# A change to a kernel

A Trainium2 kernel in raw Bass. Each change is traced through the code before it is run; then its result is given, and at the end why.

## The inputs

From the reference program:

~~~python
kernel_name = 'mk_hybrid_d1_jaxref_r8_ef65d2'
~~~

The reference program's inputs, by name, type and shape:

~~~text
L0_attn_a_x: float32 [4, 512, 128]
L0_attn_a_w_qkv: float32 [128, 384]
L0_attn_a_b_qkv: float32 [384]
L0_attn_a_w_proj: float32 [128, 128]
L0_attn_a_b_proj: float32 [128]
L0_attn_b_Wq: float32 [128, 128]
L0_attn_b_bq: float32 [128]
L0_attn_b_Wd: float32 [128, 32]
L0_attn_b_bd: float32 [32]
L0_attn_b_Wu: float32 [32, 256]
L0_attn_b_bu: float32 [256]
L0_attn_b_Wo: float32 [128, 128]
L0_attn_b_bo: float32 [128]
L0_ffn_wqkv: float32 [2, 128, 1536]
L0_ffn_q_scale: float32 [2, 64]
L0_ffn_k_scale: float32 [2, 64]
L0_ffn_wo: float32 [2, 512, 128]
L0_ffn_ln_g: float32 [2, 128]
L0_ffn_ln_b: float32 [2, 128]
L0_ffn_w1: float32 [2, 128, 682]
L0_ffn_b1: float32 [2, 682]
L0_ffn_w2: float32 [2, 341, 128]
L0_ffn_b2: float32 [2, 128]
~~~

## The kernel

This version passes the check below. Parts that the changes do not touch are left out, as marked.

~~~python
from contextlib import ExitStack
import numpy as np
import concourse.bass as bass
from concourse import mybir
F32 = mybir.dt.float32
F32R = mybir.dt.float32r
BF16 = mybir.dt.bfloat16
ACT = mybir.ActivationFunctionType
ALU = mybir.AluOpType
AX_X = mybir.AxisListType.X
P = 128
T = 512
NB = 2
BANKS = 8
HA, DA = 16, 8
# ... lines 16 to 21 left out
HW, DW, WIN = 8, 64, 64
PAIRS = HW // 2
TILES = T // P
LAYERS = 2
QK_SCALE = 8.0
HID = 341
# ... lines 28 to 43 left out
def constants():
# ... lines 45 to 52 left out
    half = np.arange(0, DW, 2, dtype=np.float32)
# ... lines 54 to 57 left out
    scale = base[None, :] ** ((t - T // 2) / np.float32(WIN // 2))[:, None]
    freqs, scale = (np.concatenate([a, a], -1) for a in (freqs, scale))
    cos, sin = np.cos(freqs), np.sin(freqs)
    sin = sin * np.where(np.arange(DW) < DW // 2, -1, 1)[None, :]
# ... lines 62 to 92 left out
def build(nc, a, out):
    x_d = a["L0_attn_a_x"]
    B = x_d.shape[0]
    with ExitStack() as top:
        def sb(name, shape, dt=F32, ctx=top):
            return ctx.enter_context(nc.sbuf_tensor(name, shape, dt))
        psum = top.enter_context(nc.psum_tensor("psum", [P, BANKS, T], F32))
        const = sb("const", [P, CONST_COLS])
        constb = sb("constb", [P, CONSTB_COLS], BF16)
        X = sb("X", [P, NB, T])
        Y = sb("Y", [P, NB, T])
        HH = sb("HH", [P, NB, T], F32R)
        HL = sb("HL", [P, NB, T], F32R)
        eps = sb("eps", [P, 1])
# ... lines 107 to 117 left out
        wo = sb("wo", [P, LAYERS, PAIRS, P])
        w1 = sb("w1", [P, LAYERS, 2 * HID])
        w2 = sb("w2", [P, LAYERS, 3, P])
        b1 = sb("b1", [P, LAYERS, 6])
        vecs = sb("vecs", [P, LAYERS, 3])
# ... lines 123 to 129 stand in the diff
        def cstb(name, lo=0, n=None):
            s, e = CONSTB[name]
            return constb[:, s + lo:e if n is None else s + lo + n]
        ident = cst("ident")
        def feed_forward_weights():
            pieces = []
# ... lines 136 to 143 stand in the diff
                    *((b1[0:w, layer, 3 * part + i:3 * part + i + 1],
                       row("L0_ffn_b1")[:, HID * part + lo:HID * part + lo + w].rearrange("a (p c) -> (a p) c", c=1))
                      for part in range(2) for i, (lo, w) in enumerate(HID_BLOCKS)),
                    (vecs[:, layer, 0:1], row("L0_ffn_ln_g").rearrange("a (p c) -> (a p) c", c=1)),
                    (vecs[:, layer, 1:2], row("L0_ffn_ln_b").rearrange("a (p c) -> (a p) c", c=1)),
                    (vecs[:, layer, 2:3], row("L0_ffn_b2").rearrange("a (p c) -> (a p) c", c=1)),
                ]
                for i, name in enumerate(("L0_ffn_q_scale", "L0_ffn_k_scale")):
# ... lines 152 to 154 left out
                    for half in range(2):
                        dst, src = at + 32 * half, 32 * (1 - half)
                        pieces.append((qks[:, 1, layer, dst:dst + 32], v[:, src:src + 32].to_broadcast([P, 32])))
            return pieces
        def wqkv_of(layer):
# ... lines 160 to 181 left out
        with block:
# ... lines 183 to 193 left out
            def _(sp):
                n = 0
                sp.dma_start(constb_f[:, :], a["constb"]).then_inc(s("tables"), 16)
                sp.wait_ge(s("minus"), 1)
                sp.dma_start(minus_ones[0], minus[:, :]).then_inc(s("loaded"), 16)
# ... lines 199 to 204 left out
                ):
                    sp.dma_start(dst, src).then_inc(s("loaded"), 16)
                    n += 16
                sp.wait_ge(s("loaded"), n)
# ... lines 209 to 215 stand in the diff
        g = Kept()
        g.psum, g.X, g.Y, g.eps, g.cst = psum, X, Y, eps, cst
        g.cstb, g.ident, g.x_d, g.wa, g.wpa = cstb, ident, x_d, wa, wpa
# ... lines 219 to 225 stand in the diff
            with ExitStack() as late:
                attention_a(nc, a, g, pair, late)
                feed_forward(nc, g, 0)
                attention_b(nc, g)
                feed_forward(nc, g, 1)
                store(nc, g, out, pair)
SHIFTED = [(slice(0, 64), slice(0, T), slice(0, T)), (slice(64, P), slice(1, T), slice(0, T - 1))]
def shift_high(nc, s, g, n, tag=""):
    for rows, to, of in SHIFTED:
        last = nc.vector.tensor_copy(g.HH[rows, n, to], g.Y[rows, n, of])
    last.then_inc(s(tag + "shift_high"), 1)
def shift_low(engine, wait_ge, s, g, n, tag="", one_at_a_time=False):
    wait_ge(s(tag + "shift_high"), 1)
    for i, (rows, to, of) in enumerate(SHIFTED):
        engine.tensor_tensor(g.HL[rows, n, to], g.Y[rows, n, of], g.HH[rows, n, to].bitcast(F32),
                             ALU.subtract).then_inc(s(tag + "shifted"), 1)
        if one_at_a_time:
            wait_ge(s(tag + "shifted"), i + 1)
def attention_a(nc, a, g, pair, late):
    psum, X, Y, ident = g.psum, g.X, g.Y, g.ident
    wa, wpa, bqk, bpa, x_d, parts_d = g.wa, g.wpa, g.bqk, g.bpa, g.x_d, g.parts_d
    OC = g.OC = late.enter_context(nc.sbuf_tensor("OC", [P, NB, 4, T], F32))
    with ExitStack() as ctx:
        def sb(name, shape, dt=F32):
            return ctx.enter_context(nc.sbuf_tensor(name, shape, dt))
# ... lines 251 to 254 left out
        def stack_up(sp, n, sem):
            for w, stack in ((0, QS), (1, KS)):
                slot = 0
                for first, last in RUNS:
# ... lines 259 to 261 left out
                    sp.dma_start(stack[DA * slot:DA * (slot + count), n, :, :], src).then_inc(sem, 16)
                    slot += count
            sp.dma_start(KS[GUARD_ROW:GUARD_ROW + 1, n, :, :], g.minus_ones).then_inc(sem, 16)
        with ExitStack() as prep:
# ... lines 266 to 276 left out
            with block:
# ... lines 278 to 287 left out
                def _(pool):
                    for i, stack in enumerate((QS, KS)):
                        rows = stack[64:P, :, :, :].rearrange("p n h t -> p (n h t)").bitcast(F32)
# ... lines 291 to 316 left out
                def _(act):
# ... lines 318 to 322 left out
                    for n in range(NB):
                        for w in range(2):
                            act.wait_ge(s("qk"), 2 * n + w + 1)
                            nc.scalar.activation(QF[:, n, w, :], psum[:, 4 * n + w, :], ACT.Identity,
                                                 bias=bqk[:, w:w + 1]).then_inc(s("qk_biased"), 1)
# ... lines 328 to 351 left out
                            nc.vector.tensor_copy(PRT[:, n, w, 1, :], R1[:, n, w, :]).then_inc(s("mid"), 1)
# ... lines 353 to 356 left out
        with ExitStack() as main:
            def sm(name, shape, dt=F32):
                return main.enter_context(nc.sbuf_tensor(name, shape, dt))
            PT = sm("PT", [P, 8, 4, T])
# ... lines 361 to 375 left out
            def bank(*use):
                return (0, 1, 7)[at[use] % 3]
# ... lines 378 to 383 left out
                    def take(*use):
                        if at[use] >= 3:
                            kind, i = ring[at[use] - 3]
                            pe.wait_ge(s("maxed" if kind == "tile" else "row_made"), i + 1)
                        return bank(*use)
# ... lines 389 to 506 left out
    g.wqkv_h = late.enter_context(nc.sbuf_tensor("wqkv_h", [P, LAYERS, 3 * T], F32R))
    g.wqkv_l = late.enter_context(nc.sbuf_tensor("wqkv_l", [P, LAYERS, 3 * T], F32R))
    with ExitStack() as tail:
# ... lines 510 to 512 left out
        RD = st("RD", [P, NB, 4, HA])
        OT = st("OT", [P, NB, 4, HA, DA])
        ON = st("ON", [P, NB, T])
# ... lines 516 to 595 left out
def variance_pe(nc, out, squared, mean):
    for t in range(4):
        last = nc.tensor.matmul(out[:, t:t + 1], squared[:, P * t:P * t + P], mean, start=True, stop=True)
    return last
def diagonals(nc, g, out, recip):
    return nc.vector.tensor_tensor(out, g.ident[:, None, :].to_broadcast([P, 4, P]),
                                   recip[:, :, None].to_broadcast([P, 4, P]), ALU.mult)
def norm_pe(nc, pe, s, g, b, tag=""):
    psum, X = g.psum, g.X
    for n in range(NB):
        pe.wait_ge(s(tag + "x_new"), n + 1)
        nc.tensor.matmul(psum[:, 4 * n, :], g.cst("center"), X[:, n, :], start=True, stop=True)\
          .then_inc(s(tag + "ln_centered"), 1)
    for n in range(NB):
        pe.wait_ge(s(tag + "ln_squared"), n + 1)
        variance_pe(nc, psum[:, 4 * n + 3, :], b["squared"][:, n, :], g.cst("mean")).then_inc(s(tag + "ln_var"), 1)
    for n in range(NB):
        pe.wait_ge(s(tag + "ln_diag"), n + 1)
        nc.tensor.matmul(psum[:, 4 * n + 1, :], g.cst("ones"), b["diag"][:, n, :, :].rearrange("p t c -> p (t c)"),
                         start=True, stop=True).then_inc(s(tag + "ln_spread"), 1)
def norm_act(nc, act, s, g, b, tag=""):
    psum, eps = g.psum, g.eps
    nc.scalar.preload_act_table_set(SQRT)
    for n in range(NB):
        act.wait_ge(s(tag + "ln_centered"), n + 1)
        nc.scalar.activation(b["squared"][:, n, :], psum[:, 4 * n, :], ACT.Square).then_inc(s(tag + "ln_squared"), 1)
# ... lines 622 to 625 left out
def norm_dve(nc, dve, s, g, b, dst, tag=""):
    psum = g.psum
    for n in range(NB):
        dve.wait_ge(s(tag + "ln_squared"), n + 1)
        nc.vector.tensor_copy(b["centered"][:, n, :], psum[:, 4 * n, :]).then_inc(s(tag + "ln_kept"), 1)
    for n in range(NB):
        dve.wait_ge(s(tag + "ln_sd"), n + 1)
        nc.vector.reciprocal(b["recip"][:, n, :], b["recip"][:, n, :]).then_inc(s(tag + "ln_recip"), 1)
        dve.wait_ge(s(tag + "ln_recip"), n + 1)
        diagonals(nc, g, b["diag"][:, n, :, :], b["recip"][:, n, :]).then_inc(s(tag + "ln_diag"), 1)
    for n in range(NB):
        dve.wait_ge(s(tag + "ln_kept"), n + 1)
        dve.wait_ge(s(tag + "ln_spread"), n + 1)
        nc.vector.tensor_tensor(dst[:, n, :], b["centered"][:, n, :], psum[:, 4 * n + 1, :], ALU.mult)\
          .then_inc(s(tag + "y_new"), 1)
def feed_forward_plan():
    tiles = LAYERS * NB * TILES
    plan = []
    def tile(k, *stages):
        if 0 <= k < tiles:
            plan.extend((stage, k) for stage in stages)
    def group(k, *stages):
        if k % TILES == TILES - 1 and 0 <= k < tiles:
# ... lines 649 to 667 stand in the diff
    HH, HL, wqkv_h, wqkv_l = g.HH, g.HL, g.wqkv_h, g.wqkv_l
    wo, w1, w2, b1, vecs = g.wo, g.w1, g.w2, g.b1, g.vecs
    GROUPS = LAYERS * NB
    TOTAL = GROUPS * TILES
    plan = feed_forward_plan()
    def place(k):
        return k // (NB * TILES), k // TILES % NB, k % TILES
    order = []
    for stage, i in plan:
        if stage == "project":
# ... lines 678 to 688 stand in the diff
        return at[kind, i] % BANKS
    FREED = {"q": ("sin_done", lambda i: 2 * i + 1), "k": ("sin_done", lambda i: 2 * i + 2),
# ... lines 691 to 699 stand in the diff
    with ExitStack() as ctx:
        def sb(name, shape, dt=F32):
# ... lines 702 to 724 stand in the diff
        s = Phase(nc, f"f{call}")
        block = nc.Block()
        with block:
            @block.sync
# ... lines 729 to 752 stand in the diff
                        k = i
# ... lines 754 to 784 stand in the diff
                    x = at[kind, i]
                    if x >= BANKS:
                        earlier, j = order[x - BANKS]
                        name, value = FREED[earlier]
                        pe.wait_ge(s(name), value(j))
                    return psum[:, x % BANKS, :]
                def project(k):
                    layer, n, t = place(k)
                    cols = slice(P * t, P * t + P)
                    if t == 0 and layer:
                        pe.wait_ge(s("shifted"), 2 * ((layer - 1) * NB + n) + 2)
# ... lines 796 to 799 left out
                    for w, kind in enumerate("qkv"):
                        dst = take(kind, k)
                        of = slice(T * w, T * w + T)
# ... lines 803 to 806 left out
                def turn(k):
                    pe.wait_ge(s("scaled"), k + 1)
                    for w, kind in enumerate(("turned_q", "turned_k")):
                        dst = take(kind, k)
# ... lines 811 to 814 left out
                def scores(k):
                    n, t = k // TILES, k % TILES
                    dst = [take("scores", 2 * k + w) for w in range(2)]
                    for w in range(2):
                        mask = cstb("mask_first" if t == 0 and w == 0 else "mask")
                        nc.tensor.matmul(dst[w].rearrange("p (c x) -> p c x", c=PAIRS), cstb("ident"),
                                         mask[:, None, :].to_broadcast([P, PAIRS, P]),
                                         start=True, stop=False, skip_group_check=True)
                    pe.wait_ge(s("qk_copied"), 2 * k + 2)
                    for turn_ in range(2):
                        for c in range(PAIRS):
                            for j in range(2):
                                w = (j + turn_) % 2
                                rows = slice(DW * j, DW * j + DW)
                                q = WIN * w
                                last = nc.tensor.matmul(
                                    dst[w][rows, P * c:P * c + P], QT[rows, k % 3, c, q:q + WIN],
                                    KT[rows, n % 2, c, P * t + q:P * t + q + P],
                                    start=False, stop=(c == PAIRS - 1), skip_group_check=True)
# ... lines 834 to 858 stand in the diff
                    elif stage == "turn":
                        turn(i)
                    elif stage == "scores":
                        scores(i)
                    elif stage == "turn_p":
# ... lines 864 to 869 stand in the diff
                        dst = take("wo", i)
                        for c in range(PAIRS):
                            last = nc.tensor.matmul(dst, wo[:, layer, c, :], OT[:, i % 2, c, :], start=(c == 0),
# ... lines 873 to 889 stand in the diff
                        for blk, (lo, w) in enumerate(HID_BLOCKS):
                            for kind, first in (("gate", HID), ("up", 0)):
                                nc.tensor.matmul(take(kind, 3 * i + blk)[0:w, :],
                                                 w1[:, layer, first + lo:first + lo + w],
                                                 mid[:, :], start=True, stop=True).then_inc(s(kind), 1)
                    elif stage == "w2":
                        layer = i // NB
                        dst = take("w2", i)
# ... lines 898 to 901 left out
                        last.then_inc(s("w2"), 1)
            @block.scalar
            def _(act):
                nc.scalar.preload_act_table_set(EXP_AND_LN)
                for stage, i in plan:
                    if stage == "project":
                        k = i
                        for w, kind in enumerate("qk"):
                            act.wait_ge(s("projected"), 3 * k + w + 1)
                            if k >= 2:
                                act.wait_ge(s("summed_squares"), k - 1)
# ... lines 913 to 922 stand in the diff
                        act.wait_ge(s("turned"), 2 * k + 1)
                        if k >= 3:
                            act.wait_ge(s("scores"), k - 2)
                        nc.scalar.activation(QT[:, k % 3, :, :],
                                             psum[:, bank("turned_q", k), :].rearrange("p (c x) -> p c x", c=PAIRS),
                                             ACT.Copy).then_inc(s("qk_copied"), 1)
                        act.wait_ge(s("turned"), 2 * k + 2)
                        nc.scalar.activation(KT[:, n % 2, :, WIN + P * t:WIN + P * t + P],
                                             psum[:, bank("turned_k", k), :].rearrange("p (c x) -> p c x", c=PAIRS),
                                             ACT.Copy).then_inc(s("qk_copied"), 1)
                    elif stage == "soften":
                        for u in (2 * i, 2 * i + 1):
                            act.wait_ge(s("maxed"), u + 1)
                            if u >= 4:
                                act.wait_ge(s("turned_p"), u - 3)
# ... lines 938 to 962 stand in the diff
                        act.wait_ge(s("raw"), 16)
                        nc.scalar.activation(wqkv_h[:, 1, cols], raw[:, cols], ACT.Copy).then_inc(s("weights_high"), 1)
                    elif stage == "center":
# ... lines 966 to 971 stand in the diff
                        for blk, (lo, w) in enumerate(HID_BLOCKS):
                            act.wait_ge(s("gate"), 3 * i + blk + 1)
                            nc.scalar.activation(gates[0:w, blk, :], psum[0:w, bank("gate", 3 * i + blk), :],
                                                 ACT.Gelu, bias=b1[0:w, layer, 3 + blk:4 + blk])\
                              .then_inc(s("gated"), 1)
                        nc.scalar.preload_act_table_set(EXP_AND_LN)
            @block.vector
            def _(dve):
                shift_high(nc, s, g, 1, "start_")
                for stage, i in plan:
                    if stage == "rope":
# ... lines 983 to 986 left out
                        for w, kind in enumerate("qk"):
                            dve.wait_ge(s("squared"), 2 * k + w + 1)
                            x = psum[:, bank(kind, k), :]
                            nc.vector.tensor_tensor(
                                A[:, k % 2, w, :].rearrange("p (h d) -> p h d", d=DW),
                                x.rearrange("p (h d) -> p h d", d=DW),
                                g.cos[:, layer, t, w, None, :].to_broadcast([P, HW, DW]), ALU.mult)
                            nc.vector.tensor_tensor(
                                BS[:, k % 2, w, :].rearrange("p (h s d) -> p h s d", s=2, d=DW // 2),
                                x.rearrange("p (h s d) -> p h s d", s=2, d=DW // 2)[:, :, ::-1, :],
# ... lines 997 to 1008 stand in the diff
                        for u in (2 * i, 2 * i + 1):
                            if u >= 4:
                                dve.wait_ge(s("exped"), u - 3)
# ... lines 1012 to 1049 stand in the diff
                          .then_inc(s("ln_done"), 1)
                    elif stage == "w1":
                        layer = i // NB
                        for blk, (lo, w) in enumerate(HID_BLOCKS):
                            dve.wait_ge(s("up"), 3 * i + blk + 1)
                            dve.wait_ge(s("gated"), 3 * i + blk + 1)
                            if i:
                                dve.wait_ge(s("w2"), i)
                            nc.vector.scalar_tensor_tensor(
                                out=hidden[0:w, blk, :], in0=psum[0:w, bank("up", 3 * i + blk), :],
                                scalar=b1[0:w, layer, blk:blk + 1], in1=gates[0:w, blk, :],
# ... lines 1061 to 1079 stand in the diff
    with ExitStack() as ctx:
        def sb(name, shape, dt=F32):
            return ctx.enter_context(nc.sbuf_tensor("b_" + name, shape, dt))
        first = ln_buffers(lambda name, *rest: sb("1" + name, *rest))
# ... lines 1084 to 1093 left out
        DEN = sb("DEN", [P, NB, 4, HA])
        OT = sb("OT", [P, NB, 4, HA, DA])
        ON = sb("ON", [P, NB, T])
# ... lines 1097 to 1100 left out
        with block:
            @block.gpsimd
            def _(pool):
                for n in range(NB):
                    nc.gpsimd.memset(LAT[32:33, n, :], 1.0).then_inc(s("ones"), 1)
                    pool.wait_ge(s("ones"), 2 * n + 1)
                    nc.gpsimd.memset(VT[:, n, :, P:P + HA], 1.0).then_inc(s("ones"), 1)
                    pool.wait_ge(s("ones"), 2 * n + 2)
            @block.tensor
            def _(pe):
                norm_pe(nc, pe, s, g, first)
                for n in range(NB):
                    pe.wait_ge(s("y_new"), n + 1)
# ... lines 1114 to 1151 left out
            def _(act):
                norm_act(nc, act, s, g, first)
                nc.scalar.preload_act_table_set(EXP_AND_LN)
                for n in range(NB):
                    act.wait_ge(s("latent"), n + 1)
                    nc.scalar.activation(LAT[0:32, n, :], psum[0:32, 4 * n + 1, :], ACT.Identity,
                                         bias=g.bd_b[:, 0:1]).then_inc(s("latent_ready"), 1)
# ... lines 1159 to 1231 left out
    psum, X, Y = g.psum, g.X, g.Y
# ... lines 1233 to 1277 left out
~~~

## The check

Each version is built for the chip and then run in the instruction-level simulator with its race detector on. The run must end, and the outputs must be finite and agree with the reference within bounds. A version can fail by a data race, a semaphore race, a deadlock, NaN or inf, wrong values, a read of memory that it has not written, or a refusal by the build. The simulator fills memory that was never written with NaN and refuses most reads of bytes that still belong to an earlier tile.

## Change 1, to the kernel above

~~~diff
--- before.py
+++ after.py
@@ -123,7 +123,7 @@
         qks = sb("qks", [P, 2, LAYERS, 2 * DW])
         cos = sb("cos", [P, LAYERS, TILES, 2, DW])
         sin = sb("sin", [P, LAYERS, TILES, 2, DW])
-        minus_half = sb("minus_half", [P, 2 * HW])
+        tiny = sb("tiny", [P, 2 * HW])
         def cst(name, lo=0, n=None):
             s, e = CONST[name]
             return const[:, s + lo:e if n is None else s + lo + n]
@@ -136,8 +136,10 @@
             for layer in range(LAYERS):
                 def row(name):
                     return a[name][layer:layer + 1]
+                by_head = row("L0_ffn_wo").rearrange("a (cc c j d) n -> c d (a cc) j n", cc=2, c=2, j=2)
                 pieces += [
-                    (wo[:, layer, :, :], row("L0_ffn_wo").rearrange("a (c p) n -> p (a c) n", p=P)),
+                    *((wo[DW * c:DW * c + DW, layer, 2 * cc:2 * cc + 2, :], by_head[c, :, cc])
+                      for c in range(2) for cc in range(2)),
                     (w1[:, layer, :], row("L0_ffn_w1").rearrange("a p n -> (a p) n")),
                     (w2[:, layer, 0:2, :], row("L0_ffn_w2")[:, 0:256, :].rearrange("a (c p) n -> p (a c) n", p=P)),
                     (w2[0:HID - 256, layer, 2, :], row("L0_ffn_w2")[:, 256:HID, :].rearrange("a p n -> (a p) n")),
@@ -209,7 +211,7 @@
             @block.gpsimd
             def _(pool):
                 nc.gpsimd.memset(eps[:, :], LN_EPS).then_inc(s("eps"), 1)
-                nc.gpsimd.memset(minus_half[:, :], -0.5).then_inc(s("eps"), 1)
+                nc.gpsimd.memset(tiny[:, :], 1e-24).then_inc(s("eps"), 1)
                 pool.wait_ge(s("eps"), 2)
         s.close()
         casting.close()
@@ -219,7 +221,7 @@
         g.bqk, g.bpa, g.wq_b, g.bq_b, g.wd_b, g.bd_b = bqk, bpa, wq_b, bq_b, wd_b, bd_b
         g.wu_b, g.wo_b, g.bo_b, g.wo, g.w1 = wu_b, wo_b, bo_b, wo, w1
         g.w2, g.b1, g.vecs, g.qks, g.feed_forward_weights = w2, b1, vecs, qks, feed_forward_weights
-        g.HH, g.HL, g.wqkv_of, g.cos, g.sin, g.minus_half = HH, HL, wqkv_of, cos, sin, minus_half
+        g.HH, g.HL, g.wqkv_of, g.cos, g.sin, g.tiny = HH, HL, wqkv_of, cos, sin, tiny
         g.tables_and_weights_b = tables_and_weights_b
         g.parts_d, g.minus_ones = parts_d, minus_ones
         with nc.Fori(0, B // NB) as pair:
@@ -649,19 +651,20 @@
             plan.extend((stage, k // TILES) for stage in stages)
     for step in range(tiles + 6):
         tile(step, "project", "rope")
+        group(step - 5, "w2")
+        tile(step - 3, "turn_o")
+        group(step - 4, "center")
         tile(step - 1, "turn")
         tile(step - 2, "turn_p")
-        group(step - 3, "center", "var")
+        group(step - 4, "var")
         if step < 3:
             plan.append(("split", step))
         tile(step - 1, "scores")
-        group(step - 3, "deviation")
+        group(step - 3, "wo")
         tile(step - 1, "soften")
         tile(step, "scale")
-        tile(step - 1, "weigh")
         tile(step - 2, "sums")
-        group(step - 2, "wo")
-        group(step - 4, "w1", "w2")
+        group(step - 4, "w1")
     return plan
 def feed_forward(nc, g, call):
     psum, Y, eps, cst, cstb = g.psum, g.Y, g.eps, g.cst, g.cstb
@@ -678,11 +681,11 @@
             order += [("q", i), ("k", i), ("v", i)]
         elif stage == "turn":
             order += [("turned_q", i), ("turned_k", i)]
-        elif stage in ("turn_p", "scores"):
+        elif stage in ("turn_p", "scores", "sums"):
             order += [(stage, 2 * i), (stage, 2 * i + 1)]
         elif stage == "w1":
             order += [(kind, 3 * i + blk) for blk in range(3) for kind in ("gate", "up")]
-        elif stage in ("sums", "wo", "center", "var", "deviation", "w2"):
+        elif stage in ("turn_o", "wo", "center", "var", "w2"):
             order += [(stage, i)]
     at = {x: i for i, x in enumerate(order)}
     def bank(kind, i):
@@ -691,9 +694,9 @@
              "v": ("v_copied", lambda i: i + 1),
              "turned_q": ("qk_copied", lambda i: 2 * i + 1), "turned_k": ("qk_copied", lambda i: 2 * i + 2),
              "scores": ("exped", lambda i: i + 1), "turn_p": ("p_copied", lambda i: i + 1),
-             "sums": ("o_copied", lambda i: i + 1), "wo": ("y_mid", lambda i: i + 1),
-             "center": ("ln_kept", lambda i: i + 1), "var": ("ln_var_kept", lambda i: i + 1),
-             "deviation": ("ln_scaled", lambda i: i + 1), "gate": ("gated", lambda i: i + 1),
+             "sums": ("divided", lambda i: i + 1), "turn_o": ("o_copied", lambda i: i + 1),
+             "wo": ("y_mid", lambda i: i + 1), "center": ("ln_scaled", lambda i: i + 1),
+             "var": ("ln_log", lambda i: i + 1), "gate": ("gated", lambda i: i + 1),
              "up": ("hidden", lambda i: i + 1), "w2": ("y_new", lambda i: i + 1)}
     def moved(k):
         return sum(16 if i % TILES == 0 else 32 for i in range(k % 4, k + 1, 4))
@@ -702,23 +705,24 @@
             return ctx.enter_context(nc.sbuf_tensor(f"f{call}_{name}", shape, dt))
         SQ = sb("SQ", [P, 2, 2, T])
         SS = sb("SS", [P, 2, 2 * HW])
+        LN = sb("LN", [P, 2, 2 * HW])
         RN = sb("RN", [P, 2, 2 * HW])
         A = sb("A", [P, 2, 2, T])
         BS = sb("BS", [P, 2, 2, T])
         QT = sb("QT", [P, 3, PAIRS, P])
         KT = sb("KT", [P, 2, PAIRS, WIN + T])
-        V = sb("V", [P, 4, T])
-        VS = sb("VS", [P, 4, T])
+        V = sb("V", [P, 4, HW, DW + 1])
+        VS = sb("VS", [P, 4, HW, DW + 1])
         NM = sb("NM", [P, 4, PAIRS])
-        DEN = sb("DEN", [P, 4, PAIRS])
         PW = sb("PW", [P, 4, PAIRS, P])
         PT = sb("PT", [P, 4, PAIRS, P])
+        RD = sb("RD", [P, 4, PAIRS])
+        ON = sb("ON", [P, 4, PAIRS, DW])
         OT = g.OC
         mid = sb("mid", [P, T])
-        centered = sb("centered", [P, T])
         ln_squared = sb("ln_squared", [P, T])
-        ln_diag = sb("ln_diag", [P, TILES, P])
-        LR = sb("LR", [P, 2, TILES])
+        ln_log = sb("ln_log", [P, T])
+        LR = sb("LR", [P, T])
         gates = sb("gates", [P, 3, T])
         hidden = sb("hidden", [P, 3, T])
         raw = sb("raw", [P, 3 * T]) if call == 0 else None
@@ -729,24 +733,26 @@
             def _(sp):
                 if call == 0:
                     sp.dma_start(raw[:, :], g.wqkv_of(1)).then_inc(s("raw"), 16)
-                sp.wait_ge(s("zeroed"), 2)
+                sp.wait_ge(s("zeroed"), 3)
                 for stage, k in plan:
-                    if stage == "sums":
-                        continue
                     if stage == "turn":
                         sp.wait_ge(s("v_copied"), k + 1)
                         if k >= 4:
                             sp.wait_ge(s("sums"), k - 3)
-                        sp.dma_start(VS[WIN:P, k % 4, :], V[0:WIN, k % 4, :]).then_inc(s(f"moved{k % 4}"), 16)
+                        sp.dma_start(VS[WIN:P, k % 4, :, :], V[0:WIN, k % 4, :, :]).then_inc(s(f"moved{k % 4}"), 16)
                         if k % TILES:
-                            sp.dma_start(VS[0:WIN, k % 4, :], V[WIN:P, (k - 1) % 4, :])\
+                            sp.dma_start(VS[0:WIN, k % 4, :, :], V[WIN:P, (k - 1) % 4, :, :])\
                               .then_inc(s(f"moved{k % 4}"), 16)
                 for slot in range(4):
                     sp.wait_ge(s(f"moved{slot}"), moved(TOTAL - 4 + slot))
             @block.gpsimd
             def _(pool):
                 nc.gpsimd.memset(KT[:, :, :, 0:WIN], 0.0).then_inc(s("zeroed"), 1)
-                nc.gpsimd.memset(VS[0:WIN, :, :], 0.0).then_inc(s("zeroed"), 1)
+                nc.gpsimd.memset(VS[0:WIN, :, :, :], 0.0).then_inc(s("zeroed"), 1)
+                nc.gpsimd.memset(V[:, :, :, DW:DW + 1], 1.0).then_inc(s("zeroed"), 1)
+                pool.wait_ge(s("zeroed"), 3)
+                nc.gpsimd.memset(mid[64:P, 0:1], 0.0).then_inc(s("mid_zero"), 1)
+                pool.wait_ge(s("mid_zero"), 1)
                 shift_low(nc.gpsimd, pool.wait_ge, s, g, 1, "start_", True)
                 for stage, i in plan:
                     if stage == "scale":
@@ -754,31 +760,37 @@
                         pool.wait_ge(s("sin_done"), 2 * k + 2)
                         nc.gpsimd.tensor_tensor(A[:, k % 2, :, :], A[:, k % 2, :, :], BS[:, k % 2, :, :], ALU.add)\
                             .then_inc(s("rotated"), 1)
-                        pool.wait_ge(s("clipped"), k + 1)
-                        if k >= 2:
-                            pool.wait_ge(s("scaled"), k - 1)
-                        nc.gpsimd.tensor_tensor(RN[:, k % 2, :], SS[:, k % 2, :], g.minus_half[:, :], ALU.pow)\
-                            .then_inc(s("norm"), 1)
                         pool.wait_ge(s("norm"), k + 1)
                         pool.wait_ge(s("rotated"), k + 1)
                         x = A[:, k % 2, :, :].rearrange("p w (h d) -> p (w h) d", d=DW)
                         nc.gpsimd.tensor_tensor(x, x, RN[:, k % 2, :, None].to_broadcast([P, 2 * HW, DW]), ALU.mult)\
                             .then_inc(s("scaled"), 1)
-                    elif stage == "weigh":
-                        for u in (2 * i, 2 * i + 1):
-                            pool.wait_ge(s("den_recip"), u + 1)
-                            nc.gpsimd.tensor_tensor(PW[:, u % 4, :, :], PW[:, u % 4, :, :],
-                                                    DEN[:, u % 4, :, None].to_broadcast([P, PAIRS, P]), ALU.mult)\
-                                .then_inc(s("weighed"), 1)
                     elif stage == "split" and call == 0:
                         cols = slice(T * i, T * i + T)
                         pool.wait_ge(s("weights_high"), i + 1)
                         nc.gpsimd.tensor_tensor(wqkv_l[:, 1, cols], raw[:, cols], wqkv_h[:, 1, cols].bitcast(F32),
                                                 ALU.subtract).then_inc(s("weights_low"), 1)
-                    elif stage == "var":
-                        pool.wait_ge(s("ln_var_kept"), i + 1)
-                        nc.gpsimd.tensor_tensor(LR[:, 1, :], LR[:, 0, :], g.minus_half[:, 0:TILES], ALU.pow)\
-                            .then_inc(s("ln_recip"), 1)
+                    elif stage == "wo":
+                        n = i % NB
+                        pool.wait_ge(s("y_mid"), i + 1)
+                        if i:
+                            pool.wait_ge(s("up"), 3 * i)
+                        else:
+                            pool.wait_ge(s("mid_zero"), 1)
+                        nc.gpsimd.tensor_copy(mid[0:64, :], Y[0:64, n, :]).then_inc(s("shifted_mid"), 1)
+                        pool.wait_ge(s("shifted_mid"), 2 * i + 1)
+                        nc.gpsimd.tensor_copy(mid[64:P, 1:T], Y[64:P, n, 0:T - 1]).then_inc(s("shifted_mid"), 1)
+                        if i:
+                            nc.gpsimd.memset(mid[64:P, 0:1], 0.0).then_inc(s("mid_zero"), 1)
+                            pool.wait_ge(s("mid_zero"), i + 1)
+                        pool.wait_ge(s("shifted_mid"), 2 * i + 2)
+                    elif stage == "w2" and i // NB < LAYERS - 1:
+                        n = i % NB
+                        pool.wait_ge(s("y_new"), i + 1)
+                        for half, (rows, to, of) in enumerate(SHIFTED):
+                            nc.gpsimd.tensor_tensor(HL[rows, n, to], Y[rows, n, of], HH[rows, n, to].bitcast(F32),
+                                                    ALU.subtract).then_inc(s("shifted"), 1)
+                            pool.wait_ge(s("shifted"), 2 * i + half + 1)
             @block.tensor
             def _(pe):
                 def take(kind, i):
@@ -834,25 +846,35 @@
                     last.then_inc(s("scores"), 1)
                 def turn_p(k):
                     for u in (2 * k, 2 * k + 1):
-                        pe.wait_ge(s("weighed"), u + 1)
+                        pe.wait_ge(s("exped"), u + 1)
                         dst = take("turn_p", u)
                         for c in range(PAIRS):
                             last = nc.tensor.transpose(dst[:, P * c:P * c + P], PW[:, u % 4, c, :], g.ident)
                         last.then_inc(s("turned_p"), 1)
                 def sums(k):
-                    dst = take("sums", k).rearrange("p (c x) -> p c x", c=PAIRS)
-                    pe.wait_ge(s(f"moved{k % 4}"), moved(k))
                     for w, values in ((0, VS), (1, V)):
                         u = 2 * k + w
+                        if w == 0:
+                            pe.wait_ge(s(f"moved{k % 4}"), moved(k))
                         pe.wait_ge(s("p_copied"), u + 1)
+                        dst = take("sums", u)[:, 0:PAIRS * (DW + 1)].rearrange("p (c x) -> p c x", c=PAIRS)
                         for c in range(PAIRS):
                             for j in range(2):
                                 last = nc.tensor.matmul(
-                                    dst[DW * j:DW * j + DW, c, WIN * w:WIN * w + WIN],
-                                    values[:, k % 4, DW * (2 * c + j):DW * (2 * c + j) + DW],
-                                    PT[:, u % 4, c, WIN * j:WIN * j + WIN], start=True, stop=True)
-                    last.then_inc(s("sums"), 1)
-                pe.wait_ge(s("zeroed"), 2)
+                                    dst[WIN * j:WIN * j + WIN, c, :], PT[:, u % 4, c, WIN * j:WIN * j + WIN],
+                                    values[:, k % 4, 2 * c + j, :], start=True, stop=True)
+                        last.then_inc(s("sums"), 1)
+                def turn_o(k):
+                    dst = take("turn_o", k).rearrange("p (cc j w q) -> p cc j w q", cc=2, j=2, w=2)
+                    for w in range(2):
+                        u = 2 * k + w
+                        pe.wait_ge(s("divided"), u + 1)
+                        for cc in range(2):
+                            last = nc.tensor.transpose(dst[:, cc, :, w, :],
+                                                       ON[:, u % 4, 2 * cc:2 * cc + 2, :].rearrange("p c d -> p (c d)"),
+                                                       g.ident)
+                    last.then_inc(s("turned_o"), 1)
+                pe.wait_ge(s("zeroed"), 3)
                 for stage, i in plan:
                     if stage == "project":
                         project(i)
@@ -864,6 +886,8 @@
                         turn_p(i)
                     elif stage == "sums":
                         sums(i)
+                    elif stage == "turn_o":
+                        turn_o(i)
                     elif stage == "wo":
                         layer = i // NB
                         pe.wait_ge(s("o_copied"), TILES * (i + 1))
@@ -873,17 +897,14 @@
                                                     stop=(c == PAIRS - 1))
                         last.then_inc(s("wo"), 1)
                     elif stage == "center":
-                        pe.wait_ge(s("shifted_mid"), i + 1)
+                        pe.wait_ge(s("shifted_mid"), 2 * i + 2)
+                        pe.wait_ge(s("mid_zero"), i + 1)
                         nc.tensor.matmul(take("center", i), cst("center"), mid[:, :], start=True, stop=True)\
                           .then_inc(s("center"), 1)
                     elif stage == "var":
                         pe.wait_ge(s("ln_squared"), i + 1)
-                        variance_pe(nc, take("var", i), ln_squared, cst("mean")).then_inc(s("var"), 1)
-                    elif stage == "deviation":
-                        pe.wait_ge(s("ln_diag"), i + 1)
-                        nc.tensor.matmul(take("deviation", i), cst("ones"),
-                                         ln_diag[:, :, :].rearrange("p t c -> p (t c)"), start=True, stop=True)\
-                          .then_inc(s("deviation"), 1)
+                        nc.tensor.matmul(take("var", i), cst("ones"), ln_squared[:, :], start=True, stop=True)\
+                          .then_inc(s("var"), 1)
                     elif stage == "w1":
                         layer = i // NB
                         pe.wait_ge(s("ln_done"), i + 1)
@@ -913,10 +934,12 @@
                             nc.scalar.activation(SQ[:, k % 2, w, :], psum[:, bank(kind, k), :], ACT.Square)\
                               .then_inc(s("squared"), 1)
                         act.wait_ge(s("projected"), 3 * k + 3)
-                        if k >= 3:
-                            act.wait_ge(s("sums"), k - 2)
-                        nc.scalar.activation(V[:, k % 4, :], psum[:, bank("v", k), :], ACT.Copy)\
-                          .then_inc(s("v_copied"), 1)
+                        if k >= 4:
+                            act.wait_ge(s("sums"), 2 * (k - 3))
+                            act.wait_ge(s(f"moved{(k - 3) % 4}"), moved(k - 3))
+                        nc.scalar.activation(V[:, k % 4, :, 0:DW],
+                                             psum[:, bank("v", k), :].rearrange("p (h d) -> p h d", d=DW),
+                                             ACT.Copy).then_inc(s("v_copied"), 1)
                     elif stage == "turn":
                         k = i
                         n, t = k // TILES, k % TILES
@@ -938,25 +961,33 @@
                             for c in range(PAIRS):
                                 last = nc.scalar.activation(PW[:, u % 4, c, :],
                                                             psum[:, bank("scores", u), P * c:P * c + P], ACT.Exp,
-                                                            bias=NM[:, u % 4, c:c + 1],
-                                                            accum_out=DEN[:, u % 4, c:c + 1])
+                                                            bias=NM[:, u % 4, c:c + 1])
                             last.then_inc(s("exped"), 1)
+                    elif stage == "scale":
+                        k = i
+                        act.wait_ge(s("clipped"), k + 1)
+                        nc.scalar.activation(LN[:, k % 2, :], SS[:, k % 2, :], ACT.Ln).then_inc(s("log"), 1)
+                        act.wait_ge(s("log"), k + 1)
+                        if k >= 2:
+                            act.wait_ge(s("scaled"), k - 1)
+                        nc.scalar.activation(RN[:, k % 2, :], LN[:, k % 2, :], ACT.Exp, scale=-0.5)\
+                          .then_inc(s("norm"), 1)
                     elif stage == "turn_p":
                         for u in (2 * i, 2 * i + 1):
                             act.wait_ge(s("turned_p"), u + 1)
                             if u >= 4:
-                                act.wait_ge(s("sums"), (u - 4) // 2 + 1)
+                                act.wait_ge(s("sums"), u - 3)
                             nc.scalar.activation(PT[:, u % 4, :, :],
                                                  psum[:, bank("turn_p", u), :].rearrange("p (c x) -> p c x", c=PAIRS),
                                                  ACT.Copy).then_inc(s("p_copied"), 1)
-                    elif stage == "sums":
+                    elif stage == "turn_o":
                         k = i
                         m, t = k // TILES, k % TILES
-                        act.wait_ge(s("sums"), k + 1)
+                        act.wait_ge(s("turned_o"), k + 1)
                         if m >= 2:
                             act.wait_ge(s("wo"), m - 1)
                         nc.scalar.activation(OT[:, m % 2, :, P * t:P * t + P],
-                                             psum[:, bank("sums", k), :].rearrange("p (c x) -> p c x", c=PAIRS),
+                                             psum[:, bank("turn_o", k), :].rearrange("p (c x) -> p c x", c=PAIRS),
                                              ACT.Copy).then_inc(s("o_copied"), 1)
                     elif stage == "split" and call == 0:
                         cols = slice(T * i, T * i + T)
@@ -966,6 +997,14 @@
                         act.wait_ge(s("center"), i + 1)
                         nc.scalar.activation(ln_squared[:, :], psum[:, bank("center", i), :], ACT.Square)\
                           .then_inc(s("ln_squared"), 1)
+                    elif stage == "var":
+                        act.wait_ge(s("var"), i + 1)
+                        nc.scalar.activation(ln_log[:, :], psum[:, bank("var", i), :], ACT.Ln,
+                                             scale=1.0 / P, bias=eps[:, 0:1]).then_inc(s("ln_log"), 1)
+                        act.wait_ge(s("ln_log"), i + 1)
+                        if i:
+                            act.wait_ge(s("ln_scaled"), i)
+                        nc.scalar.activation(LR[:, :], ln_log[:, :], ACT.Exp, scale=-0.5).then_inc(s("ln_recip"), 1)
                     elif stage == "w1":
                         layer = i // NB
                         nc.scalar.preload_act_table_set(GELU)
@@ -997,12 +1036,12 @@
                                 g.sin[:, layer, t, w, :].rearrange("p (s d) -> p s d", s=2)[:, None, :, :]
                                  .to_broadcast([P, HW, 2, DW // 2]), ALU.mult).then_inc(s("sin_done"), 1)
                         if k >= 2:
-                            dve.wait_ge(s("norm"), k - 1)
+                            dve.wait_ge(s("log"), k - 1)
                         nc.vector.tensor_reduce(SS[:, k % 2, :],
                                                 SQ[:, k % 2, :, :].rearrange("p w (h d) -> p (w h) d", d=DW),
                                                 AX_X, ALU.add).then_inc(s("summed_squares"), 1)
                         dve.wait_ge(s("summed_squares"), k + 1)
-                        nc.vector.tensor_scalar(SS[:, k % 2, :], SS[:, k % 2, :], 1e-24, None, ALU.max)\
+                        nc.vector.tensor_tensor(SS[:, k % 2, :], SS[:, k % 2, :], g.tiny[:, :], ALU.max)\
                           .then_inc(s("clipped"), 1)
                     elif stage == "soften":
                         dve.wait_ge(s("scores"), i + 1)
@@ -1012,38 +1051,27 @@
                             nc.vector.tensor_reduce(
                                 NM[:, u % 4, :], psum[:, bank("scores", u), :].rearrange("p (c x) -> p c x", c=PAIRS),
                                 AX_X, ALU.max, negate=True).then_inc(s("maxed"), 1)
-                    elif stage == "weigh":
+                    elif stage == "sums":
                         for u in (2 * i, 2 * i + 1):
-                            dve.wait_ge(s("exped"), u + 1)
-                            nc.vector.reciprocal(DEN[:, u % 4, :], DEN[:, u % 4, :]).then_inc(s("den_recip"), 1)
+                            x = psum[:, bank("sums", u), 0:PAIRS * (DW + 1)].rearrange("p (c x) -> p c x", c=PAIRS)
+                            dve.wait_ge(s("sums"), u + 1)
+                            nc.vector.reciprocal(RD[:, u % 4, :], x[:, :, DW]).then_inc(s("den_recip"), 1)
+                            dve.wait_ge(s("den_recip"), u + 1)
+                            if u >= 4:
+                                dve.wait_ge(s("turned_o"), u // 2 - 1)
+                            nc.vector.tensor_tensor(ON[:, u % 4, :, :], x[:, :, 0:DW],
+                                                    RD[:, u % 4, :, None].to_broadcast([P, PAIRS, DW]), ALU.mult)\
+                              .then_inc(s("divided"), 1)
                     elif stage == "wo":
                         n = i % NB
                         dve.wait_ge(s("wo"), i + 1)
                         nc.vector.tensor_tensor(Y[:, n, :], Y[:, n, :], psum[:, bank("wo", i), :], ALU.add)\
                           .then_inc(s("y_mid"), 1)
-                        dve.wait_ge(s("y_mid"), i + 1)
-                        if i:
-                            dve.wait_ge(s("up"), 3 * i)
-                        nc.vector.tensor_copy(mid[0:64, :], Y[0:64, n, :])
-                        nc.vector.tensor_copy(mid[64:P, 1:T], Y[64:P, n, 0:T - 1])
-                        nc.vector.memset(mid[64:P, 0:1], 0.0).then_inc(s("shifted_mid"), 1)
-                    elif stage == "center":
-                        dve.wait_ge(s("ln_squared"), i + 1)
-                        nc.vector.tensor_copy(centered[:, :], psum[:, bank("center", i), :]).then_inc(s("ln_kept"), 1)
                     elif stage == "var":
-                        dve.wait_ge(s("var"), i + 1)
-                        if i:
-                            dve.wait_ge(s("ln_recip"), i)
-                        nc.vector.tensor_scalar(LR[:, 0, :], psum[:, bank("var", i), 0:TILES], eps[:, 0:1], None,
-                                                ALU.add).then_inc(s("ln_var_kept"), 1)
-                    elif stage == "deviation":
+                        layer = i // NB
                         dve.wait_ge(s("ln_recip"), i + 1)
-                        diagonals(nc, g, ln_diag[:, :, :], LR[:, 1, :]).then_inc(s("ln_diag"), 1)
-                        layer = i // NB
-                        dve.wait_ge(s("ln_kept"), i + 1)
-                        dve.wait_ge(s("deviation"), i + 1)
-                        nc.vector.scalar_tensor_tensor(out=mid[:, :], in0=centered[:, :], scalar=vecs[:, layer, 0:1],
-                                                       in1=psum[:, bank("deviation", i), :],
+                        nc.vector.scalar_tensor_tensor(out=mid[:, :], in0=psum[:, bank("center", i), :],
+                                                       scalar=vecs[:, layer, 0:1], in1=LR[:, :],
                                                        op0=ALU.mult, op1=ALU.mult).then_inc(s("ln_scaled"), 1)
                         dve.wait_ge(s("ln_scaled"), i + 1)
                         nc.vector.tensor_scalar(mid[:, :], mid[:, :], vecs[:, layer, 1:2], None, ALU.add)\
@@ -1061,19 +1089,17 @@
                                 op0=ALU.add, op1=ALU.mult).then_inc(s("hidden"), 1)
                     elif stage == "w2":
                         layer, n = i // NB, i % NB
+                        x = psum[:, bank("w2", i), :]
                         dve.wait_ge(s("w2"), i + 1)
-                        nc.vector.scalar_tensor_tensor(out=Y[:, n, :], in0=psum[:, bank("w2", i), :],
-                                                       scalar=vecs[:, layer, 2:3], in1=Y[:, n, :],
-                                                       op0=ALU.add, op1=ALU.add).then_inc(s("y_new"), 1)
                         if layer < LAYERS - 1:
-                            dve.wait_ge(s("y_new"), i + 1)
                             for rows, to, of in SHIFTED:
-                                last = nc.vector.tensor_copy(HH[rows, n, to], Y[rows, n, of])
-                            last.then_inc(s("shift_high"), 1)
-                            dve.wait_ge(s("shift_high"), i + 1)
-                            for rows, to, of in SHIFTED:
-                                nc.vector.tensor_tensor(HL[rows, n, to], Y[rows, n, of], HH[rows, n, to].bitcast(F32),
-                                                        ALU.subtract).then_inc(s("shifted"), 1)
+                                nc.vector.scalar_tensor_tensor(out=HH[rows, n, to], in0=x[rows, of],
+                                                               scalar=vecs[rows, layer, 2:3], in1=Y[rows, n, of],
+                                                               op0=ALU.add, op1=ALU.add).then_inc(s("high"), 1)
+                            dve.wait_ge(s("high"), 2 * i + 2)
+                        nc.vector.scalar_tensor_tensor(out=Y[:, n, :], in0=x, scalar=vecs[:, layer, 2:3],
+                                                       in1=Y[:, n, :], op0=ALU.add, op1=ALU.add)\
+                          .then_inc(s("y_new"), 1)
         s.close()
 def attention_b(nc, g):
     psum, X, Y, cst, ident = g.psum, g.X, g.Y, g.cst, g.ident
~~~

### Trace

1. Inventory, in diff order.
- `minus_half` becomes `tiny`, same shape, now 1e-24.
- `wo` is loaded by four DMAs per layer, in a head-permuted order.
- The plan changes: `w2` moves to `step - 5`; `turn_o` is new at `step - 3`; `center`/`var` move to `step - 4`; `wo` moves to `step - 3`; `weigh` and `deviation` go.
- The bank order gives two banks per `sums` and one per `turn_o`. `FREED` gains and alters entries.
- Buffers: `LN`, `RD`, `ON`, `ln_log` added; `V`/`VS` rows become 8 x 65; `DEN`, `centered`, `ln_diag` removed; `LR` becomes [P, T].
- SP: `zeroed` is 3, and the moves copy 65-wide rows.
- Pool: ones column, `mid` shift, `HL` subtraction; both powers are gone.
- PE: `sums` has queries on partitions; `turn_o` transposes; `var` is one matmul with `ones`.
- ACT: new Ln/Exp for `norm` and for `ln_recip`.
- DVE: division after the sums; `HH` written straight from the `w2` result.

2. Which names lose a writer or a waiter? `weighed`, `ln_kept`, `ln_var_kept`, `ln_diag`, `deviation` and the untagged `shift_high` vanish from the feed-forward together with their waits. `minus_half` is no longer named in the printed lines. `g.tiny` is set by the gpsimd `memset(tiny...)` in set-up. No dangling wait appears.

3. `V` slot reuse. The ACT copy for k = 4 waits `sums` >= 2 and `moved1` >= moved(1) = 32. The first means both halves of tile 0 were summed. The second covers the DMA of tile 1 that reads V slot 0. The copy writes columns 0:DW only, so the ones column from Pool stays; PE and SP both wait `zeroed` >= 3 before using it. This is ordered.

4. SP still waits `s("sums"), k - 3`, yet `sums` now rises twice per tile. Can `VS` be overwritten early? At k = 5 the slot's last VS reader is u = 2, the third increment, and SP asks for only 2. But SP first waits `v_copied` >= 6, and ACT gave that only after `act.wait_ge(s("sums"), 2 * (k - 3))` = 4. The overwrite is held back through that chain.

5. `ON` and `RD`. At u = 4 DVE waits `turned_o` >= 1, which PE gives in `turn_o(0)` at step 3, before `sums(2)` at step 4. At u = 5 the wait is again 1. For u = 6 it is 2, from `turn_o(1)` at step 4, ahead of `sums(3)` at step 5. DVE reads the sums banks, and `divided` frees them. The reciprocal is waited for before the multiply, as the Trainium skill's VectorE page requires for a same-engine read after write.

6. Bank ring at step 7. The order is q, k, v of 7; `turn_o` 4; `center` 0; turned_q, turned_k 6; `turn_p` 10, 11; `var` 0; `scores` 12, 13; `sums` 10, 11; then six for `w1`. The bank eight places after `center` 0 goes to `sums` 10, which waits `ln_scaled` >= 1. DVE gives it in `var` 0, whose inputs come from PE's `var` 0, already issued. No cycle sits there.

7. `mid`. Pool waits `y_mid` >= i + 1, then copies both halves, and the zero column is counted by `mid_zero`. PE's `center` 0 waits `shifted_mid` >= 2 and `mid_zero` >= 1. For i = 1 Pool waits `up` >= 3, all three readers of group 0. DVE rewrites `mid` only after `ln_recip`, which follows `var`, `ln_squared` and `center`. Ordered as well.

8. Norm of q and k. ACT waits `clipped` >= k + 1, takes Ln, waits `log`, takes Exp with scale -0.5; Pool waits `norm`. DVE reuses `SS` after `log` >= k - 1. The values equal the old power of -0.5. The layernorm folds 1/P into the Ln scale over a `ones` sum.

9. Now run the plan across the layer boundary. TILES = 4, NB = 2, LAYERS = 2, so `tiles` = 16 and steps run 0 to 21. Group 0 fires where the offset step equals 3: `wo` 0 at step 6; `center`, `var`, `w1` 0 at step 7; `w2` 0 at step 8. Within step 8 the list begins `tile(step, "project", "rope")`, and only then `group(step - 5, "w2")`. So project 8 stands before `w2` 0. The old plan put `w2` 0 at the end of step 7, before project 8.

10. Does project 8 depend on `w2` 0? `place(8)` gives layer 1, n = 0, t = 0. The line `if t == 0 and layer: pe.wait_ge(s("shifted"), 2 * ((layer - 1) * NB + n) + 2)` therefore waits for `shifted` >= 2. The only writers of `shifted` are Pool's two subtractions in `stage == "w2"`; the opening `shift_low` uses the tag `start_` and hence `start_shifted`. So the count is 0 when PE arrives.

11. Follow the writers back. Pool's `w2` 0 waits `y_new` >= 1. DVE's `w2` 0 gives it after `dve.wait_ge(s("w2"), i + 1)` = 1. PE gives `w2` only in its own `w2` 0 branch, after project 8 in its single instruction stream. The PE's early pull of weight loads, in the Trainium skill's TensorE page, cannot carry a matmul past a waiting one: matmuls stay in program order. PE waits on Pool, Pool on DVE, DVE on PE.

12. Could an omitted line break the circle? The wait, the plan and the dispatch loop `for stage, i in plan` are all printed. The hidden lines of `project` come after the wait. Project 12 repeats the pattern with `w2` 1 at step 12, but it is never reached.

13. Remaining places. The four `wo` pieces match c (partition half), cc and j. `turn_o`'s output is ordered cc, j, w, q, with (c d) on partitions, and it agrees with that weight order. Pool touches SBUF only. `sums` uses 4 x 65 = 260 fp32 columns, inside one bank. Net growth in the feed-forward is about 4.5 KiB per partition; the total cannot be formed from the printed lines.

14. Weighing: no earlier race or build refusal was found in steps 2 to 8 and 13. The cycle of steps 9 to 11 holds on every schedule, in the first feed-forward call, before any output is stored. The forecast is a deadlock, with PE standing at `shifted` >= 2 in front of project 8.

Verdict before the run: it deadlocks (chance of passing: 3 in 100).

### Result

The version deadlocked.

~~~text
DeadlockException: Deadlock detected!
simulate(): machine quiescent with 16 timeline(s) still parked — deadlock:
  core 0 I-1861: parked on SemWait { wait: SyncWait { sync_type: semaphore, id: 171, ant_name: Some("f0_v_copied"), wait_mode: sem_ge_imm, wait_value: Some(9), wait_reg: None }, receive_overhead_ns: 0 }
  core 0 I-1960: parked on SemWait { wait: SyncWait { sync_type: semaphore, id: 188, ant_name: Some("f0_y_new"), wait_mode: sem_ge_imm, wait_value: Some(1), wait_reg: None }, receive_overhead_ns: 35 }
  core 0 I-2610: parked on SemWait { wait: SyncWait { sync_type: semaphore, id: 189, ant_name: Some("f0_shifted"), wait_mode: sem_ge_imm, wait_value: Some(2), wait_reg: None }, receive_overhead_ns: 12 }
  core 0 I-3792: parked on SemWait { wait: SyncWait { sync_type: semaphore, id: 191, ant_name: Some("f0_projected"), wait_mode: sem_ge_imm, wait_value: Some(25), wait_reg: None }, receive_overhead_ns: 4 }
  core 0 I-4391: parked on SemWait { wait: SyncWait { sync_type: semaphore, id: 212, ant_name: Some("f0_squared"), wait_mode: sem_ge_imm, wait_value: Some(17), wait_reg: None }, receive_overhead_ns: 7 }
[cut]
~~~

## Trying a fix

Steps 9 to 11 found this fault. PE's I-2610 waits `f0_shifted` for 2 before project 8, Pool's I-1960 waits `f0_y_new` for 1, and DVE's `f0_squared` 17 is rope 8, also ahead of `w2` 0. Moving `w2` before both frees them, at steps 8 and 12.

~~~diff
--- before.py
+++ after.py
@@ -651,6 +651,6 @@
             plan.extend((stage, k // TILES) for stage in stages)
     for step in range(tiles + 6):
+        group(step - 5, "w2")
         tile(step, "project", "rope")
-        group(step - 5, "w2")
         tile(step - 3, "turn_o")
         group(step - 4, "center")
~~~

At step 8, `w2` 0 needs only `hidden` from step 7, and DVE and Pool now reach their `w2` branches before rope 8 and scale 8. The ring moves: `w2` 0 takes the bank of `sums` 10, q 8 that of `sums` 11, k and v those of gate 0 and up 0, all freed by step 7 stages. Project 12 follows alike. Layer 1 never ran, so a hidden race or wrong values remain the main risk, a modest one. Chance of passing: 86 in 100.

The patched version passed the check.

The pass confirms the one-line move in the simulator's check, with layer 1 included (the patched version was not run on a chip). It cures the fault and keeps the `step - 5` offset. Projects 8 and 12 need `w2` 0 and `w2` 1 in any order, and at steps 16 and 20, where `w2` 2 and `w2` 3 stand, there is no project. "`w2` 0 needs only `hidden` from step 7" is false: `take("w2", i)` also waits `divided` >= 11, for the bank of `sums` 10. The printed part of PE's `w2` branch shows no wait for `hidden`; that wait is inferred, and lines 898 to 901 of the branch are left out.

## Why change 1 failed

A wait can be met only if nothing that leads to its count stands behind that same wait, either in the waiting engine's own stream or behind another engine's wait that depends on it. Here each engine walks `plan` in order, so `w2` 0 on PE stood behind project 8, which needed its result. In the earlier kernel the same `shifted` wait was protected by w2 0 closing step 7. A chip would hang too, since the Trainium skill's page on debugging hangs names unsatisfiable semaphore waits as a cause (not run).

The trace in hindsight. The forecast of a deadlock was right, and steps 9 to 11 decided it.

Step 11's "PE waits on Pool, Pool on DVE, DVE on PE" holds as a chain of dependencies, but the last link at the actual stop runs through ACT. DVE stands in rope 8, waiting for ACT's `squared`, and ACT waits for PE's `projected` from project 8. DVE never reaches its `w2` 0. A patch that moved `w2` 0 ahead of project 8 on PE alone would still deadlock, because rope 8 would stand before `w2` 0 on DVE; the shared plan moves both at once.

Step 7's "all three readers of group 0" is false. PE reads `mid` in `center` 0 and in six w1 matmuls, three gate and three up. The wait `up` >= 3 still covers them, as the third up is the last.

Step 13's growth of "about 4.5 KiB" comes to 4,448 bytes, about 4.3 KiB, from the printed buffers. The failing run stopped before layer 1 of the first feed-forward; the patched version ran through it and showed no second fault.

To carry over. When stages move in a plan that every engine walks in order, take each wait on another stage's result, such as the first one of a new layer, and follow its producers back through every engine's stream. If none of them stands behind that wait, the wait closes no circle. Listing every producing stage before the waiting one is a simple order to aim for, but it is not required where the producing engine can reach its stage without the waiting one.
